# A change to a kernel

A Trainium2 kernel in raw Bass. Each change is traced through the code before it is run; then its result is given, and at the end why.

## The inputs

From the reference program:

~~~python
kernel_name = 'mk_conv_attn_hybrid_d4_conv_nhwc128_r4_1b296e'
~~~

The reference program's inputs, by name, type and shape:

~~~text
x: float32 [16, 56, 56, 32]
L0_conv_w_qkv: float32 [32, 384]
L0_conv_pos_emb: float32 [13, 13]
L0_conv_w_out: float32 [128, 32]
L0_conv_b_out: float32 [32]
L1_conv_router: float32 [64, 10, 32]
L1_conv_bo_time: float32 [32]
L1_conv_bo_send: float32 [32]
L1_conv_bo_recv: float32 [32]
L1_conv_g1: float32 [32]
L1_conv_be1: float32 [32]
L1_conv_g2: float32 [32]
L1_conv_be2: float32 [32]
L1_conv_g3: float32 [32]
L1_conv_be3: float32 [32]
L1_conv_g4: float32 [32]
L1_conv_be4: float32 [32]
L1_conv_W1a: float32 [32, 128]
L1_conv_b1a: float32 [128]
L1_conv_W2a: float32 [128, 32]
L1_conv_b2a: float32 [32]
L1_conv_W1b: float32 [32, 128]
L1_conv_b1b: float32 [128]
L1_conv_W2b: float32 [128, 32]
L1_conv_b2b: float32 [32]
L2_attn_W_Q: float32 [32, 32]
L2_attn_W_K: float32 [32, 32]
L2_attn_W_V: float32 [32, 32]
L2_ffn_gate_w: float32 [16, 32]
L2_ffn_gate_b: float32 [16]
L2_ffn_weight1: float32 [16, 33, 128]
L2_ffn_weight2: float32 [16, 129, 32]
L3_attn_Wq: float32 [32, 32]
L3_attn_Wk: float32 [32, 32]
L3_attn_Wv: float32 [32, 32]
L3_ffn_gate_w: float32 [16, 32]
L3_ffn_gate_b: float32 [16]
L3_ffn_weight1: float32 [16, 33, 128]
L3_ffn_weight2: float32 [16, 129, 32]
~~~

## The kernel

This version passes the check below. Parts that the changes do not touch are left out, as marked.

~~~python
from contextlib import ExitStack
import concourse.bass as bass
from concourse import mybir
from concourse.alu_op_type import AluOpType as ALU
class Shared:
    pass
F32, BF16, I32 = mybir.dt.float32, mybir.dt.bfloat16, mybir.dt.int32
ACT = mybir.ActivationFunctionType
AX = mybir.AxisListType
P = 128
C = 32
S = 56 * 56
NT = -(-S // P)
LAST = S - (NT - 1) * P
NEG = -1e30
def make_constants(nc, ctx):
    def sb(name, shape, dt):
        return ctx.enter_context(nc.sbuf_tensor(name, shape, dt))
    k = Shared()
    k.ident = sb("ident", [P, P], F32)
# ... lines 21 to 51 left out
    NB = m.NB
    QB = 512
# ... lines 54 to 57 left out
    RING, RE = 7, 21
    LEAD, LAG, BATCH = 28, 6, 12
    def rows(t):
        return P if t < LT else LAST
# ... lines 62 to 85 left out
        img, j, bank = SCORES[n]
        return bank[-1][0] >= QT * j
    BATCHES = []
    for img in range(NB):
# ... lines 90 to 94 left out
    NS, NM = len(SCORES), NB * sum(len(max_banks(j)) + 1 for j in range(NJ))
# ... lines 96 to 98 left out
    for img in range(NB):
# ... lines 100 to 112 left out
    for img in range(NB):
# ... lines 114 to 131 left out
    PLACE = {x: n for n, x in enumerate(BANKED)}
# ... lines 133 to 142 left out
        def sb(name, shape, dt=F32):
            return ctx.enter_context(nc.sbuf_tensor(f"{tag}_{name}", shape, dt))
        def pb(name, shape, dt=F32):
            return ctx.enter_context(nc.psum_tensor(f"{tag}_{name}", shape, dt))
        def sem(name):
            return ctx.enter_context(nc.semaphore(f"{tag}_{name}"))
# ... lines 149 to 152 left out
        MEAN, RSTD = sb("mean", [P, NT]), sb("rstd", [P, 2, NT])
# ... lines 154 to 159 left out
        NM_ = sb("nm", [P, 2, NJ, QT])
# ... lines 161 to 163 left out
        OT = sb("ot", [P, 2, QT, C])
# ... lines 165 to 168 left out
        R = [pb(f"r{i}", [P, QB]) for i in range(RING)]
        ACC = pb("acc", [P, QB])
        def bank_of(x):
            return R[PLACE[("mask", x[1]) if x[0] == "max" and x[1] in MASK_AT else x] % RING]
        w_in, w_mm, w_out = sem("w_in"), sem("w_mm"), sem("w_out")
        with nc.Block() as block:
            @block.sync
            def _(sp):
                sp.dma_start(WQ[:], wq).then_inc(w_in, 16)
                sp.dma_start(WK[:], wk).then_inc(w_in, 16)
                sp.dma_start(WV[:], wv).then_inc(w_in, 16)
            @block.tensor
            def _(pe):
                pe.wait_ge(w_in, 48)
                b = k.basis[:, 0:C]
                nc.tensor.matmul(ACC[0:C, 0:C], WQ[:], b, start=True, stop=True).then_inc(w_mm, 1)
                pe.wait_ge(w_out, 1)
                nc.tensor.matmul(ACC[0:C, 0:C], WK[:], b, start=True, stop=True).then_inc(w_mm, 1)
                pe.wait_ge(w_out, 2)
                nc.tensor.matmul(ACC[0:C, 0:C], WQB[:], WKB[:], start=True, stop=True).then_inc(w_mm, 1)
                pe.wait_ge(w_out, 3)
                nc.tensor.matmul(ACC[:, 0:C], k.basis[:], WV[:], start=True, stop=True).then_inc(w_mm, 1)
            @block.vector
            def _(dve):
                nc.vector.memset(EPS[:], eps)
                nc.vector.memset(V[:, :, :, 0:1], 1.0)
                nc.vector.memset(VR[:, :, :, 0:1], 1.0)
                nc.vector.memset(MX[:], -3.0e38)
                dve.wait_ge(w_mm, 1)
                nc.vector.tensor_copy(WQB[:], ACC[0:C, 0:C]).then_inc(w_out, 1)
                dve.wait_ge(w_mm, 2)
                nc.vector.tensor_copy(WKB[:], ACC[0:C, 0:C]).then_inc(w_out, 1)
                dve.wait_ge(w_mm, 3)
                nc.vector.tensor_scalar(A[:], ACC[0:C, None, 0:C].to_broadcast([C, QT, C]), float(C) ** -0.5, None,
                                        ALU.mult).then_inc(w_out, 1)
                dve.wait_ge(w_mm, 4)
                nc.vector.tensor_copy(WF[:, 0:C], ACC[:, 0:C]).then_inc(w_out, 1)
                for g in range(4):
                    nc.vector.tensor_copy(WF[g * C:(g + 1) * C, C:C + 1], k.ident[0:C, 0:1]).then_inc(w_out, 1)
                dve.wait_ge(w_out, 8)
                nc.vector.memset(O0[:], 0.0)
        vr_ready, v_ready = sem("vr_ready"), sem("v_ready")
        stat_step, var_ready, log_ready, root_ready = sem("stat_step"), sem("var_ready"), sem("log_ready"), sem("root_ready")
        s_full, exp_done, mask_done, pv_done = sem("s_full"), sem("exp_done"), sem("mask_done"), sem("pv_done")
        m_full, max_read, block_max, shift_in = sem("m_full"), sem("max_read"), sem("block_max"), sem("shift_in")
        item_full, item_copied, ot_ready = sem("item_full"), sem("item_copied"), sem("ot_ready")
# ... lines 215 to 217 left out
            def _(sp):
                for img in range(NB):
                    for j in range(NJ):
                        nq, r = q_tiles(j), rows(QT * j)
                        sp.wait_ge(block_max, img * NJ + j + 1)
                        for i in range(nq):
                            c = j * QB + i * P
                            for g0 in (0, C):
                                sp.dma_start(QT_[g0:g0 + 1, img % 2, c:c + r], NM_[P - r:P, img % 2, j, i:i + 1],
                                             allow_slow_non_contiguous=True).then_inc(shift_in, 16)
                        sp.wait_ge(shift_in, shifts(img, j))
# ... lines 229 to 231 left out
                def step(ins):
                    steps[0] += 1
                    ins.then_inc(stat_step, 1)
                    pool.wait_ge(stat_step, steps[0])
# ... lines 236 to 303 left out
                def bank_free(x):
                    if PLACE[x] < RING:
                        return
                    old = BANKED[PLACE[x] - RING]
                    if old[0] == "score":
                        pe.wait_ge(exp_done, old[1] + 1)
                    elif old[0] in ("max", "mask"):
                        pe.wait_ge(max_read, old[1] + 1)
                    elif old[0] == "final":
                        pe.wait_ge(ot_ready, FINAL[old] + 1)
                    else:
                        pe.wait_ge(item_copied, COPIED[old] + 1)
# ... lines 316 to 516 left out
    for _ in range(3):
# ... lines 518 to 522 left out
def token_mlps(nc, m, k, w, eps, tag):
    QD = 4
    NQ = m.NB // QD
    QB, TB = 512, 4
    NF = -(-NT // TB)
    W = NT * QD
    WIDE = [P, W, C]
    def rows(t):
        return P if t < NT - 1 else LAST
    def span(f):
        return QB * f, min(QB * (f + 1), S)
    STEPS = [(q, i, f) for i in range(2) for q in range(NQ) for f in range(NF)]
    NG = len(STEPS)
# ... lines 536 to 546 left out
    with ExitStack() as ctx:
        def sb(name, shape, dt=F32):
            return ctx.enter_context(nc.sbuf_tensor(f"{tag}_{name}", shape, dt))
        def pb(name, shape, dt=F32):
            return ctx.enter_context(nc.psum_tensor(f"{tag}_{name}", shape, dt))
        def sem(name):
            return ctx.enter_context(nc.semaphore(f"{tag}_{name}"))
        X = [sb(f"x{q}", [P, NT, QD, C]) for q in range(NQ)]
        SQ = [sb(f"sq{i}", [P, NT, QD, C]) for i in range(2)]
        MEAN, VAR, RT, TM = [sb(n, [P, W]) for n in ("mean", "var", "rt", "tm")]
        RX, RU, RZ = 3, 2, 2
        XT = [sb(f"xT{i}", [P, QB]) for i in range(RX)]
        HS = [sb(f"hs{i}", [P, QB]) for i in range(2 * QD)]
        Z = [sb(f"z{i}", [P, QB]) for i in range(RZ)]
        W1 = [sb(f"w1{n}", [P, HID]) for n in "ab"]
        W2 = [sb(f"w2{n}", [HID, C]) for n in "ab"]
# ... lines 563 to 567 left out
        BB = [sb(f"bb{n}", [P, 1]) for n in "ab"]
        B2 = [sb(f"b2{n}", [P, 1]) for n in "ab"]
# ... lines 570 to 573 left out
        U = [pb(f"u{i}", [P, QB]) for i in range(RU)]
        OB = pb("ob", [P, QB])
        LOADS = 2 * (4 * QD + 3) + len(ROW) - 1
        time_in, w_in, w_mm, w_step, w_ready = [sem(n) for n in ("time_in", "w_in", "w_mm", "w_step", "w_ready")]
        added, centred, scaled = sem("added"), sem("centred"), sem("scaled")
        squared, squared_act, sq_read, vec = sem("squared"), sem("squared_act"), sem("sq_read"), sem("vec")
        affine, grown, stored = sem("affine"), sem("grown"), sem("stored")
        tr_full, tr_read = sem("tr_full"), sem("tr_read")
        h_full, gelu_done = sem("h_full"), sem("gelu_done")
        u_full, z_done = sem("u_full"), sem("z_done")
        ob_full, x_done = sem("ob_full"), sem("x_done")
        def results(q, i):
            return (i * NQ + q + 1) * NF
        def images(q):
            return m.T[:, q * QD:(q + 1) * QD].rearrange("p b t c -> p t b c")
        with nc.Block() as block:
# ... lines 590 to 649 left out
            def _(dve):
                steps, wsteps = [0], [0]
                def step(ins):
                    steps[0] += 1
                    ins.then_inc(vec, 1)
                    dve.wait_ge(vec, steps[0])
# ... lines 656 to 663 left out
                def weights():
# ... lines 665 to 676 left out
                    for i in range(2):
                        ins = nc.vector.tensor_copy(BB[i][:], U[i][:, 1:2])
# ... lines 679 to 718 left out
            def _(pe):
# ... lines 720 to 737 left out
                def hidden(g):
                    q, i, f = STEPS[g]
                    lo, hi = span(f)
# ... lines 741 to 747 left out
                def second(g):
                    q, i, f = STEPS[g]
                    lo, hi = span(f)
                    bank = U[g % RU]
# ... lines 752 to 759 left out
                def flip_back(g):
# ... lines 761 to 764 left out
                    for t in range(TB * f, min(TB * f + TB, NT)):
                        c0, r = (t % TB) * P, rows(t)
# ... lines 767 to 779 left out
            def _(act):
# ... lines 781 to 783 left out
                def take_flip(g):
                    lo, hi = span(STEPS[g][2])
                    act.wait_ge(tr_full, g + 1)
                    nc.scalar.copy(XT[g % RX][:, 0:hi - lo], TR[:, 0:hi - lo]).then_inc(tr_read, 1)
                def take_hidden(g, b):
                    q, i, f = STEPS[g]
                    lo, hi = span(f)
# ... lines 791 to 793 left out
                def take_z(g):
                    q, i, f = STEPS[g]
                    lo, hi = span(f)
# ... lines 797 to 799 left out
                def take_out(g):
                    q, i, f = STEPS[g]
                    act.wait_ge(ob_full, g + 1)
                    if f < NF - 1:
                        ins = nc.scalar.copy(X[q][:, TB * f:TB * f + TB].rearrange("p t b c -> p (t b c)"), OB[:])
                    else:
                        ins = nc.scalar.copy(X[q][0:LAST, NT - 1].rearrange("p b c -> p (b c)"), OB[0:LAST, 0:P])
# ... lines 807 to 825 left out
IMG = 56
# ... lines 827 to 829 left out
K = WS * WS
SLOT = 64
HEADS = 4
def window_attention(nc, m, k, wqkvT, pos, w_out, b_out, eps, tag, load):
    NB = m.NB
    HK = HEADS * K
# ... lines 836 to 838 left out
    NF = -(-NT // 4)
    NBK = -(-NT // 16)
    SQ_, SK_ = 4, 3
    HALF = HK * 2
    def rows(t):
        return P if t < NT - 1 else LAST
    with ExitStack() as ctx:
        def sb(name, shape, dt=F32):
            return ctx.enter_context(nc.sbuf_tensor(f"{tag}_{name}", shape, dt))
        def pb(name, shape, dt=F32):
            return ctx.enter_context(nc.psum_tensor(f"{tag}_{name}", shape, dt))
        def sem(name):
            return ctx.enter_context(nc.semaphore(f"{tag}_{name}"))
# ... lines 852 to 855 left out
        XR = sb("xr", [C, S])
        OT = sb("ot", [2 * C, S])
        PT = sb("pt", [P, 2, 2 * HALF])
# ... lines 859 to 866 left out
        VE, RS, TM, SH = [sb(x, [C, 1]) for x in ("ve", "rs", "tm", "sh")]
# ... lines 868 to 879 left out
        w_in, pos_in, w_mm, w_st, w_pl = sem("w_in"), sem("pos_in"), sem("w_mm"), sem("w_st"), sem("w_pl")
# ... lines 881 to 884 left out
        mx_full, nmx_done, max_done = sem("mx_full"), sem("nmx_done"), sem("max_done")
        exq_done, sum_done, ln_done, shift_done = sem("exq_done"), sem("sum_done"), sem("ln_done"), sem("shift_done")
        shift_in = sem("shift_in")
        s_full, exp_done, pv_done = sem("s_full"), sem("exp_done"), sem("pv_done")
# ... lines 889 to 892 left out
        for img in range(1, NB):
# ... lines 894 to 920 left out
        with nc.Block() as block:
            @block.tensor
            def _(pe):
                def flip(img, f):
# ... lines 925 to 929 left out
                    for t in range(4 * f, min(4 * f + 4, NT)):
                        c0 = (t % 4) * P
# ... lines 932 to 944 left out
                def pairs(banks, n, buf, slot):
                    for p in range(NW // 2):
                        bank = banks[p // 2]
                        c0 = (p % 2) * HK
# ... lines 949 to 954 left out
                def maxima(n):
                    pe.wait_ge(mk_ready, n + 1)
                    pe.wait_ge(mk_half, n + 1)
                    if n:
                        pe.wait_ge(max_done, n)
                    for last in pairs(MXB, n, MK, k_slot(n)):
                        pass
                    last.then_inc(mx_full, 1)
# ... lines 963 to 968 left out
                def weigh(n):
# ... lines 970 to 972 left out
                    for pp in range(NW // 4):
                        c0 = pp * K
# ... lines 975 to 982 left out
                def back(img, f):
                    pe.wait_ge(dp_read, DP_AT[("back", img, f)])
                    g0 = img % 2 * C
                    for t in range(16 * f, min(16 * f + 16, NT)):
                        c0, r = (t % 16) * C, rows(t)
# ... lines 988 to 1044 left out
            def _(act):
                def take_flip(img, f):
                    lo, hi = 512 * f, min(512 * f + 512, S)
# ... lines 1048 to 1105 left out
            def _(dve):
# ... lines 1107 to 1127 left out
                def take_sum(n):
                    dve.wait_ge(exq_done, n + 1)
                    nc.vector.tensor_reduce(LS[:], EXQ[:].rearrange("p (a c) -> p a c", c=K), AX.X,
                                            ALU.add).then_inc(sum_done, 1)
                def take_log(n):
                    dve.wait_ge(ln_done, n + 1)
                    nc.vector.tensor_tensor(NMX[:, n % 2, :], NMX[:, n % 2, :], LN[:],
                                            ALU.subtract).then_inc(shift_done, 1)
                def take_flip(n):
                    dve.wait_ge(dp_full, DP_AT[("nm", n)] + 1)
# ... lines 1138 to 1140 left out
                def stats(img):
                    base = img * STATS
                    steps = [0]
                    def step(ins):
                        steps[0] += 1
                        ins.then_inc(stat_step, 1)
                        dve.wait_ge(stat_step, base + steps[0])
                    dve.wait_ge(bn_done, (img + 1) * NF)
# ... lines 1149 to 1152 left out
                    nc.vector.tensor_scalar(SH[:], TM[:], -1.0, None, ALU.mult).then_inc(stat_done, 1)
                    dve.wait_ge(stat_done, img + 1)
                def bn(img, f):
                    lo, hi = 512 * f, min(512 * f + 512, S)
                    dve.wait_ge(yp_read, YP_AT[("flip", img, f)] + 1)
                    nc.vector.bn_stats(BN[:, f, :], XR[:, lo:hi]).then_inc(bn_done, 1)
# ... lines 1159 to 1183 left out
                def out_rows(img, f):
                    lo, hi = 16 * f, min(16 * f + 16, NT)
# ... lines 1186 to 1191 left out
                    nc.vector.tensor_tensor(t, t, DP[:, 0:(full - lo) * C], ALU.add).then_inc(dp_read, 1)
                done = [0]
                def setup(ins):
                    done[0] += 1
                    ins.then_inc(w_st, 1)
# ... lines 1197 to 1259 left out
            def _(pool):
                def windows(img):
                    for i in range(NW):
                        y0 = WS * i + DISP
                        parts = [(0, WS, y0)] if i < NW - 1 else [(0, WS - DISP, y0), (WS - DISP, DISP, 0)]
                        for r0, nr, y in parts:
                            src = XR[:, y * IMG:(y + nr) * IMG].rearrange("c (y x) -> c y x", x=IMG)
                            for j0, nj, c0, ncol, x in ((0, NW - 1, 0, WS, DISP),
                                                        (NW - 1, 1, 0, WS - DISP, IMG - WS + DISP),
                                                        (NW - 1, 1, WS - DISP, DISP, 0)):
                                dst = XW[0:C, img % 2, i * NW + j0:i * NW + j0 + nj, 0:K]\
                                    .rearrange("c j (y x) -> c y j x", x=WS)[:, r0:r0 + nr, :, c0:c0 + ncol]
                                if nj > 1:
                                    s = src[:, :, x:x + nj * WS].rearrange("c y (j x) -> c y j x", x=WS)
                                else:
                                    s = src[:, :, None, x:x + ncol]
                                last = nc.gpsimd.tensor_scalar(dst, s, RS[:], SH[:], ALU.mult, ALU.add)
                    last.then_inc(xw_ready, 1)
                done = [0]
                def setup(ins):
                    done[0] += 1
                    ins.then_inc(w_pl, 1)
                    pool.wait_ge(w_pl, done[0])
                def fetch(img):
                    pool.wait_ge(loaded[min(img, 3)], 32 if img < 3 else 32 * (NB - 3))
                    nc.gpsimd.tensor_copy(XC[:], m.T[:, img]).then_inc(xc_ready, 1)
                def ones(par):
                    setup(nc.gpsimd.memset(XW[ONE:ONE + 1, par, :, 0:K], 1.0))
                    idn = XW[BIAS:BIAS + K, par, :, 0:K]
                    setup(nc.gpsimd.affine_select(out=idn, in_=idn, compare_op=ALU.not_equal, fill=1.0, base=0,
                                                  pattern=[[0, NW * NW], [-1, K]], channel_multiplier=1))
# ... lines 1291 to 1293 left out
                for i, v in enumerate((lambda t: t[:, :, 4:7], lambda t: t[:, 4:7, :])):
# ... lines 1295 to 1306 left out
                for img in range(NB):
# ... lines 1308 to 1310 left out
                    windows(img)
            @block.sync
            def _(sp):
                load(sp, 0, loaded[0])
                for i, t in enumerate((WQT, WKT, WVT)):
                    sp.dma_start(t[:], wqkvT[i * P:(i + 1) * P, :].rearrange("(h d) c -> d h c", d=C)).then_inc(w_in, 16)
                sp.dma_start(WO[:], w_out.rearrange("(h d) c -> d h c", d=C)).then_inc(w_in, 16)
                sp.dma_start(BO[:], b_out[:, None]).then_inc(w_in, 16)
                for q in range(K):
                    a, b = WS - 1 - q // WS, WS - 1 - q % WS
                    sp.dma_start(MSK[BIAS + q:BIAS + q + 1, 0, :].rearrange("p (a b) -> p a b", a=WS),
                                 pos[None, a:a + WS, b:b + WS]).then_inc(pos_in, 16)
                load(sp, 1, loaded[1])
                load(sp, 2, loaded[2])
                for n in range(N):
                    if n + 3 < NB:
                        load(sp, n + 3, loaded[3])
                    sp.wait_ge(dp_read, DP_AT[("nm", n)] + 1)
                    if n:
                        sp.wait_ge(shift_in, 32 * n)
                    for half in range(2):
                        sp.dma_start(MQ[ONE:ONE + 1, q_slot(n), half].rearrange("o p h c -> o (p h) c"),
                                     NMT[:, n % 2, half * SLOT:half * SLOT + K]).then_inc(shift_in, 16)
                sp.wait_ge(shift_in, 32 * N)
E_ = 16
TOPK = 8
TAKEN = -3.0e38
def expert_choice(nc, m, k, gate_wT, gate_b, weight1, weight2, tag):
# ... lines 1339 to 1353 stand in the diff
        def pb(name, shape, dt=F32):
# ... lines 1355 to 1364 stand in the diff
        W1 = sb("w1", [C + 1, E_, HID])
# ... lines 1366 to 1582 stand in the diff
    with nc.Block() as block:
        @block.gpsimd
        def _(pool):
            nc.gpsimd.memset(m.T[:, m.NB], 0.0).then_inc(cleared, 1)
            pool.wait_ge(cleared, 1)
            nc.gpsimd.memset(m.T[LAST:P, :, NT - 1], 0.0).then_inc(cleared, 1)
            pool.wait_ge(cleared, 2)
def load_image(m, x, sp, i, loaded):
    sp.dma_start(m.T[:, i, 0:NT - 1, :],
                 x[i, 0:(NT - 1) * P, :].rearrange("(t p) c -> p t c", p=P)).then_inc(loaded, 16)
    sp.dma_start(m.T[0:LAST, i, NT - 1, :], x[i, (NT - 1) * P:S, :]).then_inc(loaded, 16)
def store_images(nc, m, out):
    stored = m.sem("T_stored")
    with nc.Block() as block:
        @block.sync
        def _(sp):
            for i in range(m.NB):
                sp.dma_start(out[i, 0:(NT - 1) * P, :].rearrange("(t p) c -> p t c", p=P),
                             m.T[:, i, 0:NT - 1, :]).then_inc(stored, 16)
                sp.dma_start(out[i, (NT - 1) * P:S, :], m.T[0:LAST, i, NT - 1, :]).then_inc(stored, 16)
            sp.wait_ge(stored, 32 * m.NB)
def program(nc, a, out):
    with ExitStack() as ctx:
        k = make_constants(nc, ctx)
        m = Shared()
        m.NB = NB
        m.sem = lambda name: ctx.enter_context(nc.semaphore(name))
        m.T = ctx.enter_context(nc.sbuf_tensor("T", [P, NB + 1, NT, C], F32))
        m.mean = ctx.enter_context(nc.sbuf_tensor("mean", [P, NB + 1, NT], F32))
        m.rstd = ctx.enter_context(nc.sbuf_tensor("rstd", [P, NB + 1, NT], F32))
# ... lines 1613 to 1616 left out
        for layer, wq, wk, wv in (("L2", "W_Q", "W_K", "W_V"), ("L3", "Wq", "Wk", "Wv")):
            causal_attention(nc, m, k, *(a[f"{layer}_attn_{w}"] for w in (wq, wk, wv)), 1e-5, f"{layer}a")
            expert_choice(nc, m, k, *(a[f"{layer}_ffn_{w}"] for w in ("gate_w", "gate_b", "weight1", "weight2")),
# ... lines 1620 to 1623 left out
def kernel(**inputs):
# ... lines 1625 to 1630 left out
    for name, value in inputs.items():
# ... lines 1632 to 1634 left out
        if name in TRANSPOSED:
            v = v.T
        if name == "x":
            v = v.reshape(NB, S, C)
        v = _np.ascontiguousarray(v)
        arrays[f"in_{name}"] = v
        args[name] = nc.dram_tensor(f"in_{name}", v.shape, _mybir.dt.from_np(v.dtype), kind="ExternalInput").ap()
    out = nc.dram_tensor("out_0", (NB, S, C), F32, kind="ExternalOutput").ap()
    program(nc, args, out)
    r = _run(nc, [arrays], core_ids=[0])
    return r.results[0]["out_0"].reshape(NB, IMG, IMG, C)
~~~

## The check

Each version is built for the chip and then run in the instruction-level simulator with its race detector on. The run must end, and the outputs must be finite and agree with the reference within bounds. A version can fail by a data race, a semaphore race, a deadlock, NaN or inf, wrong values, a read of memory that it has not written, or a refusal by the build. The simulator fills memory that was never written with NaN and refuses most reads of bytes that still belong to an earlier tile.

## Change 1, to the kernel above

~~~diff
--- before.py
+++ after.py
@@ -1339,15 +1339,31 @@
     QD = 4
     NH = 2
     NI = QD * NH
-    NO = m.NB // NI
+    NG = m.NB // NI
     QB = 512
-    CH = -(-S // QB)
     TB = QB // P
-    NB4 = -(-NT // TB)
+    NF = -(-NT // TB)
+    HALVES = [(0, 3 * TB), (3 * TB, NT)]
     def rows(t):
         return P if t < NT - 1 else LAST
     def span(f):
         return QB * f, min(QB * (f + 1), S)
+    def tiles(f):
+        return range(TB * f, min(TB * f + TB, NT))
+    FILLS = []
+    for g in range(NG):
+        for f in range(NF + 1):
+            if f < NF:
+                FILLS += [("xT", g, 0, f), ("xT", g, 1, f)]
+            if f:
+                FILLS += [("lg", g, 0, f - 1)]
+    for g in range(NG):
+        FILLS += [("wT", g, 0, f) for f in range(NF)]
+    for g in range(NG):
+        FILLS += [("out", g, h, f) for f in range(NF) for h in range(NH)]
+    PLACE = {x: n for n, x in enumerate(FILLS)}
+    BY_ACT = {x: n for n, x in enumerate(x for x in FILLS if x[0] != "out")}
+    BY_DVE = {x: n for n, x in enumerate(x for x in FILLS if x[0] == "out")}
     with ExitStack() as ctx:
         def sb(name, shape, dt=F32):
             return ctx.enter_context(nc.sbuf_tensor(f"{tag}_{name}", shape, dt))
@@ -1355,10 +1371,11 @@
             return ctx.enter_context(nc.psum_tensor(f"{tag}_{name}", shape, dt))
         def sem(name):
             return ctx.enter_context(nc.semaphore(f"{tag}_{name}"))
-        XN = sb("xn", [P, NT, NI, C])
-        XT = sb("xT", [P, S])
-        LG = sb("lg", [P, S])
-        EX = sb("ex", [P, S])
+        RX = 2
+        XN = [sb(f"xn{g}", [P, NT, NI, C]) for g in range(NG)]
+        XT = [[sb(f"xT{h}{i}", [P, QB]) for i in range(RX)] for h in range(NH)]
+        LG = [sb(f"lg{g}", [P, S]) for g in range(NG)]
+        EX = [sb(f"ex{g}", [P, S]) for g in range(NG)]
         WT = sb("wT", [P, NT, P])
         GW = sb("gw", [P, QD * E_])
         GB = sb("gb", [P, 1])
@@ -1366,217 +1383,264 @@
         W2 = sb("w2", [HID, E_, C])
         B2 = sb("b2", [C, E_])
         SAME = sb("same", [P, QD, C])
-        M8 = sb("m8", [P, TOPK])
-        NM = sb("nm", [P, 1])
-        SUM = sb("sum", [P, 1])
-        RS = sb("rs", [P, 1])
+        M8 = [sb(f"m8{g}", [P, TOPK]) for g in range(NG)]
+        NM, SUM, RS = [[sb(f"{n}{g}", [P, 1]) for g in range(NG)] for n in ("nm", "sum", "rs")]
         PM = sb("pm", [P, QD, C])
-        PL = sb("pl", [P, C])
-        PN = sb("pn", [P, C])
+        PL, PN, OB = [sb(n, [P, C]) for n in ("pl", "pn", "ob")]
         PT = sb("pT", [C + 1, E_, NI])
         HT = sb("hT", [HID, E_ * NI])
         OT = sb("oT", [C, NI, E_])
-        OB = sb("ob", [P, C])
         OK = sb("ok", [P, QD, C])
         RING = 4
         R = [pb(f"r{i}", [P, QB]) for i in range(RING)]
-        PP = pb("pp", [P, QD * C])
-        SM = [pb(f"sm{i}", [P, P]) for i in range(3)]
-        w_in, w_set = sem("w_in"), sem("w_set")
+        PP = pb("pp", [P, NG, QD * C])
+        SM = [pb(f"sm{i}", [P, NG, P]) for i in range(3)]
+        def bank_of(x):
+            return R[PLACE[x] % RING]
+        set_done, same_step = sem("set_done"), sem("same_step")
+        gate_in, bias_in, w_in = sem("gate_in"), sem("bias_in"), sem("w_in")
+        norm_step, vec = sem("norm_step"), sem("vec")
+        ring_full, act_read, dve_read = sem("ring_full"), sem("act_read"), sem("dve_read")
+        max_done, exp_done, picked = sem("max_done"), sem("exp_done"), sem("picked")
+        pooled, mean_ready, turned, pt_ready = sem("pooled"), sem("mean_ready"), sem("turned"), sem("pt_ready")
+        hidden, gelu_done, second, ot_ready = sem("hidden"), sem("gelu_done"), sem("second"), sem("ot_ready")
+        ot_turned, ok_ready = sem("ot_turned"), sem("ok_ready")
         with nc.Block() as block:
-            @block.vector
-            def _(dve):
-                nc.vector.memset(GW[:], 0.0).then_inc(w_set, 1)
-                nc.vector.memset(PT[:], 1.0).then_inc(w_set, 1)
-                dve.wait_ge(w_set, 2)
             @block.gpsimd
             def _(pool):
-                s1, s2 = sem("s1"), sem("s2")
-                nc.gpsimd.memset(SAME[:], 1.0).then_inc(s1, 1)
-                pool.wait_ge(s1, 1)
+                nc.gpsimd.memset(SAME[:], 1.0).then_inc(same_step, 1)
                 n = 1
                 for h in range(NH):
                     part = SAME[h * 64:(h + 1) * 64]
                     for sign, base in ((1, 0), (-1, E_ - 1)):
+                        pool.wait_ge(same_step, n)
                         nc.gpsimd.affine_select(out=part, in_=part, compare_op=ALU.is_ge, fill=0.0, base=base,
                                                 pattern=[[-sign * E_, QD], [0, C]],
-                                                channel_multiplier=sign).then_inc(s1, 1)
+                                                channel_multiplier=sign).then_inc(same_step, 1)
                         n += 1
-                        pool.wait_ge(s1, n)
             @block.sync
             def _(sp):
-                sp.wait_ge(w_set, 1)
+                sp.wait_ge(set_done, 1)
                 for b in range(QD):
-                    sp.dma_start(GW[b * C:(b + 1) * C, b * E_:(b + 1) * E_], gate_wT).then_inc(w_in, 16)
+                    sp.dma_start(GW[b * C:(b + 1) * C, b * E_:(b + 1) * E_], gate_wT).then_inc(gate_in, 16)
                 for b in range(NI):
-                    sp.dma_start(GB[b * E_:(b + 1) * E_, :], gate_b[:, None]).then_inc(w_in, 16)
+                    sp.dma_start(GB[b * E_:(b + 1) * E_, :], gate_b[:, None]).then_inc(bias_in, 16)
                 sp.dma_start(W1[:], weight1.rearrange("e d h -> d e h")).then_inc(w_in, 16)
                 sp.dma_start(W2[:], weight2[:, 0:HID, :].rearrange("e h o -> h e o")).then_inc(w_in, 16)
                 sp.dma_start(B2[:], weight2[:, HID, :].rearrange("e o -> o e"), allow_slow_non_contiguous=True).then_inc(w_in, 16)
-                sp.wait_ge(w_in, 16 * (QD + NI + 3))
-        norm_step = sem("norm_step")
-        ring_full, ring_read_a, ring_read_v = sem("ring_full"), sem("ring_read_a"), sem("ring_read_v")
-        vec, exp_done = sem("vec"), sem("exp_done")
-        pooled_done, small_full, gelu_done = sem("pooled_done"), sem("small_full"), sem("gelu_done")
-        FILLS = [(x, h, f) for h in range(NH) for x in ("xT", "lg") for f in range(NB4)]
-        FILLS += [("wT", 0, f) for f in range(NB4)]
-        N_A = len(FILLS)
-        FILLS += [("out", h, f) for h in range(NH) for f in range(NB4)]
-        N_V = len(FILLS) - N_A
-        N_ALL = N_A + N_V
-        VEC = 13
-        with nc.Fori(0, NO) as o:
-            with nc.Block() as block:
-                @block.tensor
-                def _(pe):
-                    def free(n):
-                        if n >= RING:
-                            prev = n - RING
-                            if prev < N_A:
-                                pe.wait_ge(ring_read_a, o * N_A + prev + 1)
-                            else:
-                                pe.wait_ge(ring_read_v, o * N_V + prev - N_A + 1)
-                    for n, (x, h, f) in enumerate(FILLS):
-                        free(n)
-                        pe.nop(nofuse=True)
-                        bank = R[n % RING]
-                        lo, hi = span(f)
-                        if x == "xT":
-                            if f == 0:
-                                pe.wait_ge(norm_step, o * NH * 2 + 2 * h + 2)
-                            for t in range(TB * f, min(TB * f + TB, NT)):
+                sp.wait_ge(w_in, 48)
+            @block.vector
+            def _(dve):
+                norms, vecs = [0], [0]
+                def step(ins):
+                    vecs[0] += 1
+                    ins.then_inc(vec, 1)
+                    dve.wait_ge(vec, vecs[0])
+                def normalise(g, part):
+                    a, b = HALVES[part]
+                    img = slice(g * NI, (g + 1) * NI)
+                    shape = [P, b - a, NI, C]
+                    x = XN[g][:, a:b]
+                    for src, stat, op in ((m.T[:, img, a:b].rearrange("p b t c -> p t b c"), m.mean, ALU.subtract),
+                                          (x, m.rstd, ALU.mult)):
+                        nc.vector.tensor_tensor(
+                            x, src, stat[:, img, a:b].rearrange("p b t -> p t b")[:, :, :, None].to_broadcast(shape),
+                            op).then_inc(norm_step, 1)
+                        norms[0] += 1
+                        dve.wait_ge(norm_step, norms[0])
+                def maxima(g):
+                    dve.wait_ge(act_read, BY_ACT[("lg", g, 0, NF - 1)] + 1)
+                    step(nc.vector.max(M8[g][:], LG[g][:]))
+                    nc.vector.tensor_scalar(NM[g][:], M8[g][:, 0:1], -1.0, None, ALU.mult).then_inc(max_done, 1)
+                def pick(g):
+                    dve.wait_ge(exp_done, g + 1)
+                    step(nc.vector.match_replace(LG[g][:], M8[g][:], LG[g][:], TAKEN))
+                    nc.vector.scalar_tensor_tensor(out=EX[g][:], in0=LG[g][:], scalar=TAKEN, in1=EX[g][:],
+                                                   op0=ALU.is_equal, op1=ALU.mult).then_inc(picked, 1)
+                    step(nc.vector.reciprocal(RS[g][:], SUM[g][:]))
+                def take_pooled(g):
+                    dve.wait_ge(pooled, g + 1)
+                    step(nc.vector.tensor_tensor(PM[:], PP[:, g].rearrange("p (b c) -> p b c", b=QD), SAME[:], ALU.mult))
+                    step(nc.vector.tensor_reduce(PL[:], PM[:].rearrange("p b c -> p c b"), AX.X, ALU.add))
+                    nc.vector.tensor_scalar(PN[:], PL[:], RS[g][:], None, ALU.mult).then_inc(mean_ready, 1)
+                def take_turned(g):
+                    dve.wait_ge(turned, g + 1)
+                    nc.vector.tensor_copy(PT[0:C].rearrange("c e b -> c b e"),
+                                          SM[0][0:C, g, :].rearrange("c (b e) -> c b e", e=E_)).then_inc(pt_ready, 1)
+                def take_second(g):
+                    dve.wait_ge(second, g + 1)
+                    nc.vector.tensor_tensor(OT[:].rearrange("o b e -> o e b"),
+                                            SM[2][0:C, g, :].rearrange("o (e b) -> o e b", b=NI),
+                                            B2[:][:, :, None].to_broadcast([C, E_, NI]), ALU.add).then_inc(ot_ready, 1)
+                    dve.wait_ge(ot_turned, g + 1)
+                    step(nc.vector.tensor_scalar(OB[:], SM[0][:, g, 0:C], RS[g][:], None, ALU.mult))
+                    nc.vector.tensor_tensor(OK[:], SAME[:], OB[:][:, None, :].to_broadcast([P, QD, C]),
+                                            ALU.mult).then_inc(ok_ready, 1)
+                def results(g):
+                    for f in range(NF):
+                        for h in range(NH):
+                            x = ("out", g, h, f)
+                            r, nt = (P, TB) if f < NF - 1 else (LAST, 1)
+                            img = slice(g * NI + h * QD, g * NI + (h + 1) * QD)
+                            dve.wait_ge(ring_full, PLACE[x] + 1)
+                            t = m.T[0:r, img, TB * f:TB * f + nt, :].rearrange("p b t c -> p t b c")
+                            nc.vector.tensor_tensor(
+                                t, t, bank_of(x)[0:r, 0:nt * P].rearrange("p (t b c) -> p t b c", t=nt, b=QD),
+                                ALU.add).then_inc(dve_read, 1)
+                nc.vector.memset(GW[:], 0.0).then_inc(set_done, 1)
+                nc.vector.memset(PT[:], 1.0).then_inc(set_done, 1)
+                dve.wait_ge(set_done, 2)
+                normalise(0, 0)
+                normalise(0, 1)
+                normalise(1, 0)
+                maxima(0)
+                normalise(1, 1)
+                pick(0)
+                maxima(1)
+                pick(1)
+                dve.wait_ge(same_step, 5)
+                dve.wait_ge(w_in, 48)
+                take_pooled(0)
+                take_turned(0)
+                take_pooled(1)
+                take_second(0)
+                take_turned(1)
+                results(0)
+                take_second(1)
+                results(1)
+                dve.wait_ge(dve_read, len(BY_DVE))
+            @block.tensor
+            def _(pe):
+                def bank_free(x):
+                    n = PLACE[x]
+                    if n >= RING:
+                        old = FILLS[n - RING]
+                        if old in BY_ACT:
+                            pe.wait_ge(act_read, BY_ACT[old] + 1)
+                        else:
+                            pe.wait_ge(dve_read, BY_DVE[old] + 1)
+                def front(g):
+                    for x in FILLS:
+                        if x[0] == "xT" and x[1] == g:
+                            _, _, h, f = x
+                            bank_free(x)
+                            pe.wait_ge(norm_step, 2 * (2 * g + (1 if tiles(f)[0] >= HALVES[1][0] else 0)) + 2)
+                            for t in tiles(f):
                                 c0, r = (t % TB) * P, rows(t)
-                                last = nc.tensor.transpose(bank[:, c0:c0 + r],
-                                                           XN[0:r, t, QD * h:QD * (h + 1)].rearrange("p b c -> p (b c)"),
+                                last = nc.tensor.transpose(bank_of(x)[:, c0:c0 + r],
+                                                           XN[g][0:r, t, QD * h:QD * (h + 1)].rearrange("p b c -> p (b c)"),
                                                            k.ident[0:r, 0:r])
-                        elif x == "lg":
-                            pe.wait_ge(ring_read_a, o * N_A + FILLS.index(("xT", h, f)) + 1)
-                            pe.nop(nofuse=True)
-                            last = nc.tensor.matmul(bank[64 * h:64 * h + 64, 0:hi - lo], GW[:], XT[:, lo:hi],
-                                                    start=True, stop=True)
-                        elif x == "wT":
-                            if f == 0:
-                                pe.wait_ge(vec, o * VEC + 4)
-                                pe.nop(nofuse=True)
-                            for t in range(TB * f, min(TB * f + TB, NT)):
-                                c0, r = (t % TB) * P, rows(t)
-                                last = nc.tensor.transpose(bank[0:r, c0:c0 + P], EX[:, t * P:t * P + r], k.ident[:])
+                            last.then_inc(ring_full, 1)
+                        elif x[0] == "lg" and x[1] == g:
+                            f = x[3]
+                            lo, hi = span(f)
+                            bank_free(x)
+                            pe.wait_ge(gate_in, 16 * QD)
+                            for h in range(NH):
+                                pe.wait_ge(act_read, BY_ACT[("xT", g, h, f)] + 1)
+                                last = nc.tensor.matmul(bank_of(x)[64 * h:64 * h + 64, 0:hi - lo], GW[:],
+                                                        XT[h][f % RX][:, 0:hi - lo], start=True, stop=True)
+                            last.then_inc(ring_full, 1)
+                def turn_weights(g):
+                    pe.wait_ge(picked, g + 1)
+                    for f in range(NF):
+                        x = ("wT", g, 0, f)
+                        bank_free(x)
+                        for t in tiles(f):
+                            c0, r = (t % TB) * P, rows(t)
+                            last = nc.tensor.transpose(bank_of(x)[0:r, c0:c0 + P], EX[g][:, t * P:t * P + r], k.ident[:])
+                        last.then_inc(ring_full, 1)
+                def pool_tokens(g):
+                    for f in range(NF):
+                        pe.wait_ge(act_read, BY_ACT[("wT", g, 0, f)] + 1)
+                        for t in tiles(f):
+                            r = rows(t)
+                            for h in range(NH):
+                                last = nc.tensor.matmul(PP[64 * h:64 * h + 64, g], WT[0:r, t, 64 * h:64 * h + 64],
+                                                        XN[g][0:r, t, QD * h:QD * (h + 1)].rearrange("p b c -> p (b c)"),
+                                                        start=(t == 0), stop=(t == NT - 1))
+                    last.then_inc(pooled, 1)
+                def first_layer(g):
+                    pe.wait_ge(mean_ready, g + 1)
+                    if g:
+                        pe.wait_ge(ok_ready, g)
+                    nc.tensor.transpose(SM[0][0:C, g], PN[:], k.ident[:]).then_inc(turned, 1)
+                    pe.wait_ge(w_in, 48)
+                    pe.wait_ge(pt_ready, g + 1)
+                    for e in range(E_):
+                        last = nc.tensor.matmul(SM[1][:, g, e * NI:(e + 1) * NI], W1[:, e, :], PT[:, e, :],
+                                                start=True, stop=True)
+                    last.then_inc(hidden, 1)
+                def second_layer(g):
+                    pe.wait_ge(gelu_done, g + 1)
+                    for e in range(E_):
+                        last = nc.tensor.matmul(SM[2][0:C, g, e * NI:(e + 1) * NI], W2[:, e, :],
+                                                HT[:, e * NI:(e + 1) * NI], start=True, stop=True)
+                    last.then_inc(second, 1)
+                    pe.wait_ge(ot_ready, g + 1)
+                    nc.tensor.transpose(SM[0][:, g, 0:C], OT[:].rearrange("o b e -> o (b e)"),
+                                        k.ident[0:C, 0:C]).then_inc(ot_turned, 1)
+                def out(g):
+                    pe.wait_ge(ok_ready, g + 1)
+                    for f in range(NF):
+                        pair = [("out", g, h, f) for h in range(NH)]
+                        for x in pair:
+                            bank_free(x)
+                        for t in tiles(f):
+                            c0, r = (t % TB) * P, rows(t)
+                            for h, x in enumerate(pair):
+                                ins = nc.tensor.matmul(bank_of(x)[0:r, c0:c0 + P],
+                                                       EX[g][64 * h:64 * h + 64, t * P:t * P + r],
+                                                       OK[64 * h:64 * h + 64].rearrange("p b c -> p (b c)"),
+                                                       start=True, stop=True)
+                                if t == tiles(f)[-1]:
+                                    ins.then_inc(ring_full, 1)
+                front(0)
+                front(1)
+                turn_weights(0)
+                pool_tokens(0)
+                turn_weights(1)
+                first_layer(0)
+                pool_tokens(1)
+                second_layer(0)
+                first_layer(1)
+                out(0)
+                second_layer(1)
+                out(1)
+            @block.scalar
+            def _(act):
+                def exponential(g):
+                    act.wait_ge(max_done, g + 1)
+                    nc.scalar.activation(EX[g][:], LG[g][:], ACT.Exp, bias=NM[g][:],
+                                         accum_out=SUM[g][:]).then_inc(exp_done, 1)
+                def gelu(g):
+                    act.wait_ge(hidden, g + 1)
+                    nc.scalar.activation(HT[:], SM[1][:, g, :], ACT.Gelu).then_inc(gelu_done, 1)
+                for x in FILLS:
+                    kind, g, h, f = x
+                    lo, hi = span(f)
+                    if kind == "out":
+                        break
+                    act.wait_ge(ring_full, PLACE[x] + 1)
+                    if kind == "xT":
+                        ins = nc.scalar.copy(XT[h][f % RX][:, 0:hi - lo], bank_of(x)[:, 0:hi - lo])
+                    elif kind == "lg":
+                        act.wait_ge(bias_in, 16 * NI)
+                        ins = nc.scalar.activation(LG[g][:, lo:hi], bank_of(x)[:, 0:hi - lo], ACT.Identity, bias=GB[:])
+                    else:
+                        if g:
+                            act.wait_ge(pooled, g)
+                        if f == NF - 1:
+                            ins = nc.scalar.copy(WT[0:LAST, NT - 1, :], bank_of(x)[0:LAST, 0:P])
                         else:
-                            if n == N_A:
-                                pe.wait_ge(ring_read_a, o * N_A + N_A)
-                                for hh in range(NH):
-                                    for t in range(NT):
-                                        r = rows(t)
-                                        s = nc.tensor.matmul(PP[64 * hh:64 * hh + 64, :],
-                                                             WT[0:r, t, 64 * hh:64 * hh + 64],
-                                                             XN[0:r, t, QD * hh:QD * (hh + 1)].rearrange("p b c -> p (b c)"),
-                                                             start=(t == 0), stop=(t == NT - 1))
-                                s.then_inc(pooled_done, 1)
-                                pe.wait_ge(vec, o * VEC + 9)
-                                nc.tensor.transpose(SM[0][0:C, :], PN[:], k.ident[:]).then_inc(small_full, 1)
-                                pe.wait_ge(vec, o * VEC + 10)
-                                for e in range(E_):
-                                    s = nc.tensor.matmul(SM[1][:, e * NI:(e + 1) * NI], W1[:, e, :], PT[:, e, :],
-                                                         start=True, stop=True)
-                                s.then_inc(small_full, 1)
-                                pe.wait_ge(gelu_done, o + 1)
-                                for e in range(E_):
-                                    s = nc.tensor.matmul(SM[2][0:C, e * NI:(e + 1) * NI], W2[:, e, :],
-                                                         HT[:, e * NI:(e + 1) * NI], start=True, stop=True)
-                                s.then_inc(small_full, 1)
-                                pe.wait_ge(vec, o * VEC + 11)
-                                pe.nop(nofuse=True)
-                                nc.tensor.transpose(SM[0][:, 0:C], OT[:].rearrange("o b e -> o (b e)"),
-                                                    k.ident[0:C, 0:C]).then_inc(small_full, 1)
-                                pe.wait_ge(vec, o * VEC + 13)
-                            for t in range(TB * f, min(TB * f + TB, NT)):
-                                c0, r = (t % TB) * P, rows(t)
-                                last = nc.tensor.matmul(bank[0:r, c0:c0 + P],
-                                                        EX[64 * h:64 * h + 64, t * P:t * P + r],
-                                                        OK[64 * h:64 * h + 64].rearrange("p b c -> p (b c)"),
-                                                        start=True, stop=True)
-                        last.then_inc(ring_full, 1)
-                @block.scalar
-                def _(act):
-                    for n in range(N_A):
-                        x, h, f = FILLS[n]
-                        bank = R[n % RING]
-                        lo, hi = span(f)
-                        act.wait_ge(ring_full, o * N_ALL + n + 1)
-                        if x == "xT":
-                            if h and f == 0:
-                                pass
-                            ins = nc.scalar.copy(XT[:, lo:hi], bank[:, 0:hi - lo])
-                        elif x == "lg":
-                            ins = nc.scalar.activation(LG[64 * h:64 * h + 64, lo:hi], bank[64 * h:64 * h + 64, 0:hi - lo],
-                                                       ACT.Identity, bias=GB[64 * h:64 * h + 64, :])
-                        else:
-                            if f == NB4 - 1:
-                                ins = nc.scalar.copy(WT[0:LAST, NT - 1, :], bank[0:LAST, 0:P])
-                            else:
-                                ins = nc.scalar.copy(WT[:, TB * f:TB * f + TB, :].rearrange("p t e -> p (t e)"), bank[:])
-                        ins.then_inc(ring_read_a, 1)
-                        if n == NH * 2 * NB4 - 1:
-                            act.wait_ge(vec, o * VEC + 2)
-                            nc.scalar.activation(EX[:], LG[:], ACT.Exp, bias=NM[:],
-                                                 accum_out=SUM[:]).then_inc(exp_done, 1)
-                    act.wait_ge(small_full, o * 4 + 2)
-                    nc.scalar.activation(HT[:], SM[1][:], ACT.Gelu).then_inc(gelu_done, 1)
-                @block.vector
-                def _(dve):
-                    for h in range(NH):
-                        img = bass.ds(o * NI + h * QD, QD)
-                        xn = XN[:, :, QD * h:QD * (h + 1), :]
-                        shape = [P, NT, QD, C]
-                        nc.vector.tensor_tensor(
-                            xn, m.T[:, img].rearrange("p b t c -> p t b c"),
-                            m.mean[:, img].rearrange("p b t -> p t b")[:, :, :, None].to_broadcast(shape),
-                            ALU.subtract).then_inc(norm_step, 1)
-                        dve.wait_ge(norm_step, o * NH * 2 + 2 * h + 1)
-                        nc.vector.tensor_tensor(
-                            xn, xn, m.rstd[:, img].rearrange("p b t -> p t b")[:, :, :, None].to_broadcast(shape),
-                            ALU.mult).then_inc(norm_step, 1)
-                    n = [0]
-                    def step(ins):
-                        n[0] += 1
-                        ins.then_inc(vec, 1)
-                        dve.wait_ge(vec, o * VEC + n[0])
-                    dve.wait_ge(ring_read_a, o * N_A + NH * 2 * NB4)
-                    dve.nop(nofuse=True)
-                    step(nc.vector.max(M8[:], LG[:]))
-                    step(nc.vector.tensor_scalar(NM[:], M8[:, 0:1], -1.0, None, ALU.mult))
-                    dve.wait_ge(exp_done, o + 1)
-                    dve.nop(nofuse=True)
-                    step(nc.vector.match_replace(LG[:], M8[:], LG[:], TAKEN))
-                    step(nc.vector.scalar_tensor_tensor(out=EX[:], in0=LG[:], scalar=TAKEN, in1=EX[:],
-                                                        op0=ALU.is_equal, op1=ALU.mult))
-                    step(nc.vector.reciprocal(RS[:], SUM[:]))
-                    dve.wait_ge(pooled_done, o + 1)
-                    step(nc.vector.tensor_tensor(PM[:], PP[:].rearrange("p (b c) -> p b c", b=QD), SAME[:], ALU.mult))
-                    step(nc.vector.tensor_reduce(PL[:], PM[:].rearrange("p b c -> p c b"), AX.X, ALU.add))
-                    step(nc.vector.tensor_scalar(PN[:], PL[:], RS[:], None, ALU.mult))
-                    step(nc.vector.tensor_copy(NM[:], RS[:]))
-                    dve.wait_ge(small_full, o * 4 + 1)
-                    step(nc.vector.tensor_copy(PT[0:C].rearrange("c e b -> c b e"),
-                                               SM[0][0:C, :].rearrange("c (b e) -> c b e", e=E_)))
-                    dve.wait_ge(small_full, o * 4 + 3)
-                    step(nc.vector.tensor_tensor(OT[:].rearrange("o b e -> o e b"),
-                                                 SM[2][0:C, :].rearrange("o (e b) -> o e b", b=NI),
-                                                 B2[:][:, :, None].to_broadcast([C, E_, NI]), ALU.add))
-                    dve.wait_ge(small_full, o * 4 + 4)
-                    step(nc.vector.tensor_scalar(OB[:], SM[0][:, 0:C], RS[:], None, ALU.mult))
-                    step(nc.vector.tensor_tensor(OK[:], SAME[:], OB[:][:, None, :].to_broadcast([P, QD, C]), ALU.mult))
-                    assert n[0] == VEC
-                    for i in range(N_V):
-                        x, h, f = FILLS[N_A + i]
-                        bank = R[(N_A + i) % RING]
-                        r, nt = (P, TB) if f < NB4 - 1 else (LAST, 1)
-                        dve.wait_ge(ring_full, o * N_ALL + N_A + i + 1)
-                        t = m.T[0:r, bass.ds(o * NI + h * QD, QD), TB * f:TB * f + nt, :].rearrange("p b t c -> p t b c")
-                        nc.vector.tensor_tensor(t, t, bank[0:r, 0:nt * P].rearrange("p (t b c) -> p t b c", t=nt, b=QD),
-                                                ALU.add).then_inc(ring_read_v, 1)
-                    dve.wait_ge(ring_read_v, o * N_V + N_V)
-                    dve.nop(nofuse=True)
+                            ins = nc.scalar.copy(WT[:, TB * f:TB * f + TB, :].rearrange("p t e -> p (t e)"), bank_of(x)[:])
+                    ins.then_inc(act_read, 1)
+                    if x == ("lg", 1, 0, 1):
+                        exponential(0)
+                    if x == ("wT", 0, 0, NF - 1):
+                        exponential(1)
+                gelu(0)
+                gelu(1)
 NB = 16
 def clear_padding(nc, m):
     cleared = m.sem("T_cleared")
~~~

### Trace

**1. Hunks in order.**
- Hunk 1: NG=2 image groups and NF=7 replace the old counts. HALVES=[(0,12),(12,25)], PLACE, BY_ACT and BY_DVE are new, and the FILLS list now spans both groups.
- Hunk 2 and the start of hunk 3: XN, LG, EX, M8, NM, SUM and RS become per group, and XT becomes XT[h][2] of [P,512]. PP and SM become [P,2,128]. Many semaphores are renamed or split.
- Hunk 3: the setup block and the `Fori` loop merge into one unrolled block over five engines. The `nop(nofuse=True)` calls and the register-valued waits go.

**2. Space.** Does it fit? Bytes per partition:
- m.T 17·25·32·4=54400; mean and rstd 3400; XN 51200; XT 8192.
- LG and EX 50176; WT 12800; W1 8192 if HID is 128; W2 2048; small tensors about 3870.
- Sum about 194280.

The Trainium skill's SBUF page gives about 208 KiB usable, 212992 bytes. About 18.7 KB remains for the constants, which are mostly left out (ident is 512). Printed parts fit.
PSUM: four 2 KiB ring banks plus four 1 KiB tensors. This is eight banks if padded and fewer if packed.

**3. FILLS.** For each g the order is xT0_0, xT1_0, xT0_1, xT1_1, lg0, xT0_2, xT1_2, lg1, …, xT1_6, lg5, lg6. That is 21 fills, so g=1 starts at 21. wT occupies 42..55 and out 56..83, ordered f then h.
- PE calls front(0), front(1), turn_weights(0), (1), out(0), out(1), which matches. In `out`, h=0's last matmul increments before h=1's.
- ACT walks the same list up to "out", so BY_ACT equals PLACE.
- DVE's `results` loops f then h, as BY_DVE does (28 entries). The counts agree.

**4. Two-deep XT.** Can ACT overwrite XT[h][0] with f=2 before lg0 has read it? The copy of xT0_2 waits ring_full ≥ 6, and lg0 is fill 4 on PE, whose matmuls finish in order. In the middle, xT_5 follows lg3 in the list. At the seam, g=1's xT0_0 (place 21) needs lg6 of g=0 (place 20) done, and f=1 needs lg5 (19). Reads are covered by `act_read, BY_ACT[("xT", g, h, f)] + 1`. Closed.

**5. Ring banks.** Fill 4 waits act_read 1, fill 42 waits act_read 39, and fill 56 waits act_read 53. Fill 60 waits dve_read 1, and fill 83 waits dve_read 24. lg writes partitions 0..63 and 64..127 of one bank, and ACT reads all 128 with a full GB (8·16 partitions, bias_in 128). `start=True` for h=1 clears only its own quadrants.

**6. Interleaved out matmuls.** EX[64h:…] and OK[64h:…] are different row tiles. The PSUM page warns against two row tiles in one bank at once. The pair takes places 56 and 57, so banks 0 and 1; the next pair takes 2 and 3, and bank 0 returns only after its dve_read. No bank receives both row tiles together.

**7. Normalise.** The waits are 2·(2g+part)+2: 2, 4, 6, 8. Tile 12 starts f=3, so f=0..2 lie wholly in part 0. Each `normalise` makes two self-waited increments, so 2, 4, 6, 8 is what DVE reaches. The multiply reads x after the subtract's wait. Shapes [P,12,8,32] and [P,13,8,32] match the sliced statistics. results(0) changes images 0..7 after their normalisation.

**8. Top-k and exp order: a deadlock?** ACT stops after lg(1,1) for max_done 1.
- That lg needs xT up to f=2 of g=1, thus norm_step 6, supplied by normalise(1,0) before maxima(0).
- maxima(0) waits act_read 21, already passed. DVE then runs normalise(1,1), and pick(0) waits exp_done 1.
- maxima(1) waits act_read 42. ACT reaches it after exp(0), since PE needs only norm_step 8.
- wT(0) needs picked 1. exp(1) follows wT(0,6) and needs max_done 2, and pick(1) needs exp_done 2.

No cycle. ACT reading its own LG is covered by max_done, which DVE raises only after act_read 21 or 42. match_replace is self-waited before the next op, and RS is self-waited too.

**9. WT and PP.** Can ACT overwrite WT for g=1 while pool_tokens(0) reads it? `act.wait_ge(pooled, g)` with g=1 prevents this. PE issues pool_tokens(0) before turn_weights(1), so the wait can be met. PP[:,1] shares a bank with PP[:,0], which DVE reads. pool_tokens(1) follows first_layer(0), which waits mean_ready 1, after that read. The t==0 starts are in separate quadrants per h, and no other matmul is issued between one group's t=0 and t=24.

**10. Small chain, shared buffers.** DVE order is pooled0, turned0, pooled1, second0, turned1, results0, second1, results1.
- PN: take_pooled(1) overwrites it after take_turned(0) waited turned 1, the reader's increment.
- PT: take_turned(1) waits turned 2, which PE issues after first_layer(0)'s matmuls and after second_layer(0).
- HT: gelu(1) waits hidden 2, later on PE than second_layer(0)'s reads.
- OT: DVE waited ot_turned 1. OK: take_second(1) waits second 2, after out(0)'s matmuls on PE.
- OB: its g=0 reader raises ok_ready 1, PE waits for it, and turned 2 returns it to DVE.

PM and PL are covered by steps.

**11. SM bank collisions.** Could PE write SM[0][0:C,1] while DVE reads SM[0][:,0,0:C] for OB? `if g: pe.wait_ge(ok_ready, g)` closes it. SM[1] half 1 is written after gelu_done 1. SM[2] half 1 is written after out(0), hence after ok_ready 1.
If 1 KiB tensors were packed as PP+SM0 and SM1+SM2, would they collide? pool_tokens(1) follows pt_ready 1. The SM0 transpose in second_layer(0) follows ot_ready 1, after the PP read of take_pooled(1). SM2 writes follow gelu_done. It is safe under that packing as well.

**12. The rest of the chain.** pool_tokens(1) precedes second_layer(0), so take_pooled(1) can run before take_second(0). first_layer(1) needs mean_ready 2 and ok_ready 1, both raised before take_turned(1). out(0) needs results(0), which DVE reaches after pt_ready 2. second_layer(1) then needs gelu_done 2 and ot_ready 2. All can be met.

**13. Setup.** GW's memset is waited by SP (set_done 1) before the DMAs, and both increments come from one in-order queue. gate_in 64, bias_in 128 and w_in 48 are full totals, so a partial DMA count cannot satisfy a wait. SAME takes 1+4 increments, each issued after the last one's wait, and DVE waits 5. PT's ones row is complete by `dve.wait_ge(set_done, 2)`.

**14. Removed nops.** They followed waits with register values. The new waits are constants, and `maxima` in the window attention places several such waits before one matmul. No ordering rested on a nop's completion.

**15. Reads of unwritten bytes.** At f=6, PE writes 64 xT columns and ACT copies 64. wT writes rows 0:64 and ACT reads 0:LAST. LG spans cover 0..3136, and WT at t=24 is read to row 64 only. `results` uses LAST and nt=1.

**16. Weighing.** No fault was found. The riskiest new access is the write of PP's and SM[0]'s second half beside DVE's reads of the first, closed by mean_ready and `pe.wait_ge(ok_ready, g)`. The residual risk is the unprinted constants' share of SBUF. The forecast is a pass.

Verdict before the run: it passes the check (chance of passing: 90 in 100).

### Result

The version passed the check.

## Why change 1 passed

A near version failed with a data race:

~~~text
PsumBankConflict: PSUM bank conflict (core 0): DVE READ(L2f_sm0) and the earlier PE WRITE(L2f_sm0) both use PSUM bank 5, partitions 0-31, and nothing orders them: the earlier instruction is PE instruction #13899 and engine DVE is only synchronized with PE instructions through #13898.
Prior Instruction I-42154 :  PE Matmult wait:S[L2f_mean_ready]>=2 out=[dt.float32@L2f_sm0_set+128:[[256, 32], [1, 128]]] in=[dt.float32@ident_set:[[128, 128], [1, 128]], dt.float32@L2f_pn_set:[[32, 128], [1, 32]]] start_tensor_calc=True stop_tensor_calc=True is_transpose=True tile_size=(128, 32) tile_position=(0, 0)  update:S[L2f_turned]++1
[cut]
~~~

From that version to this one:

~~~diff
--- before.py
+++ after.py
@@ -1563,4 +1563,6 @@
                 def first_layer(g):
                     pe.wait_ge(mean_ready, g + 1)
+                    if g:
+                        pe.wait_ge(ok_ready, g)
                     nc.tensor.transpose(SM[0][0:C, g], PN[:], k.ident[:]).then_inc(turned, 1)
                     pe.wait_ge(w_in, 48)
~~~

The most fragile place is the shared bank of `SM[0]`. `second_layer(0)` ends with a transpose into `SM[0][:, 0, 0:C]`. DVE reads that transpose for `OB`, and PE goes straight on to `first_layer(1)`, which writes `SM[0][0:C, 1]`. The halves hold different bytes but lie in one bank. `mean_ready` 2 cannot protect the read, because `take_pooled(1)` raises it before `take_second(0)` begins.

The line that holds is `if g: pe.wait_ge(ok_ready, g)`. DVE raises `ok_ready` 1 only after the `OB` read, which `step` has already waited for.

The near version lacked those two lines. Its message names the PE transpose with `wait:S[L2f_mean_ready]>=2`, written at `L2f_sm0_set+128`, against a DVE read of `L2f_sm0`. DVE was synchronized only through #13898, one before #13899. The cut message does not print the DVE instruction. It is likely the `OB` `tensor_scalar`, with #13898 the transpose that raises `ot_turned`.

The deciding rule is in the message and in the Trainium skill's PSUM page: two engines must be ordered by bank and 32-partition quadrant, whatever the addresses. That page measures such overlaps on trn2 as `PSUM_COLLISION` with wrong data. The near version on a chip: not run.

The trace in hindsight. The forecast was right. Step 11 decided it: it asked about exactly this write beside the `OB` read and closed it with the `ok_ready` wait. Step 12 showed that the added wait forms no cycle.

The recount gives 21 fills per group, 14 `wT` and 28 `out`, 84 in all, and `OB` read before `ok_ready` 1.

The result settles the doubt in step 2 for the simulator: this build found room, the left-out constants included. The near message puts `L2f_sm0` in bank 5, consistent with one bank per small tensor, so the packed case in step 11 probably did not arise. Step 2 rested in part on left-out constants and on an assumed HID of 128.

To carry over. When a change puts two groups' halves of a PSUM tensor in one bank and interleaves the groups, check each PE write to one half against every DVE or ACT read of the other. A semaphore that DVE or ACT raises before that read begins does not order them.
